# A change to a kernel

A Trainium2 kernel in raw Bass. Each change is traced through the code before it is run; then its result is given, and at the end why.

## The inputs

The reference program's inputs, by name, type and shape:

~~~text
x: float32 [32, 56, 128]
ctx_1024: float32 [32, 1500, 128]
L0_xattn_gamma: float32 [128]
L0_xattn_beta: float32 [128]
L1_xattn_Wqkv: float32 [128, 384]
L1_xattn_bqkv: float32 [384]
L1_xattn_Wos: float32 [128, 128]
L1_xattn_bos: float32 [128]
L1_xattn_Wq: float32 [128, 128]
L1_xattn_bq: float32 [128]
L1_xattn_Wkv: float32 [128, 256]
L1_xattn_bkv: float32 [256]
L1_xattn_Woc: float32 [128, 128]
L1_xattn_boc: float32 [128]
L1_xattn_W1: float32 [128, 512]
L1_xattn_b1: float32 [512]
L1_xattn_W2: float32 [512, 128]
L1_xattn_b2: float32 [128]
L2_xattn_Wq: float32 [128, 128]
L2_xattn_bq: float32 [128]
L2_xattn_Wk: float32 [128, 128]
L2_xattn_bk: float32 [128]
L2_xattn_Wv: float32 [128, 128]
L2_xattn_bv: float32 [128]
L2_xattn_W1: float32 [128, 128]
L2_xattn_b1: float32 [128]
L2_xattn_W2: float32 [128, 128]
L2_xattn_b2: float32 [128]
L2_xattn_W3: float32 [128, 128]
L2_xattn_b3: float32 [128]
L2_xattn_gamma: float32 [1]
L3_xattn_ln1_g: float32 [128]
L3_xattn_ln1_b: float32 [128]
L3_xattn_ln2_g: float32 [128]
L3_xattn_ln2_b: float32 [128]
L3_xattn_ln3_g: float32 [128]
L3_xattn_ln3_b: float32 [128]
L3_xattn_a1_wq: float32 [128, 128]
L3_xattn_a1_wk: float32 [128, 128]
L3_xattn_a1_wv: float32 [128, 128]
L3_xattn_a1_wo: float32 [128, 128]
L3_xattn_a1_bo: float32 [128]
L3_xattn_a2_wq: float32 [128, 128]
L3_xattn_a2_wk: float32 [128, 128]
L3_xattn_a2_wv: float32 [128, 128]
L3_xattn_a2_wo: float32 [128, 128]
L3_xattn_a2_bo: float32 [128]
L3_xattn_ff_w1: float32 [128, 1024]
L3_xattn_ff_b1: float32 [1024]
L3_xattn_ff_w2: float32 [512, 128]
L3_xattn_ff_b2: float32 [128]
L3_xattn_d_q1: float32 [1]
L3_xattn_d_k1: float32 [1]
L3_xattn_d_v1: float32 [1]
L3_xattn_d_w1: float32 [1]
L3_xattn_d_q2: float32 [1]
L3_xattn_d_k2: float32 [1]
L3_xattn_d_v2: float32 [1]
L3_xattn_d_w2: float32 [1]
~~~

## The kernel

This version passes the check below. Parts that the changes do not touch are left out, as marked.

~~~python
from contextlib import ExitStack
import concourse.bass as bass
from concourse import mybir
ALU = mybir.AluOpType
ACT = mybir.ActivationFunctionType
AX = mybir.AxisListType
F32 = mybir.dt.float32
F16 = mybir.dt.float16
BF16 = mybir.dt.bfloat16
B, NQ, NK, D = 32, 56, 1500, 128
H, DH = 16, 8
TOK = B * NQ
CH = 448
NCH = TOK // CH
KP, NJ = 125, 12
HQ = H * NQ
NT = HQ // 128
# ... lines 18 to 30 left out
def transfers(n, buffer, each=1, buffers=2):
    return (n - buffer) * (16 * each // buffers) + 16 * each
# ... lines 33 to 35 left out
def sweep(engine, step, lag, buffers=2, aside=None, total=B):
    for n in range(4):
        step(n, n % buffers, lambda k, n=n: k <= n)
    if aside:
        aside()
    with engine.Fori(4 // buffers, total // buffers) as i:
        for r in range(buffers):
            step(i * buffers + r, r, lambda k: k >= 0)
    for n in range(total, total + lag):
        step(n, n % buffers, lambda k, n=n: n - k < total)
# ... lines 46 to 53 left out
    def sem(name):
        sems.append(nc.alloc_semaphore(name=tag + name))
        return sems[-1]
# ... lines 57 to 63 left out
        sb, ps, sem = memory(nc, ctx, tag)
# ... lines 65 to 73 left out
        sb, ps, sem = memory(nc, ctx, tag)
# ... lines 75 to 111 left out
        for at in (0, 16, 48):
# ... lines 113 to 139 left out
def load_phase(nc, m, w):
    with ExitStack() as ctx:
        sb, ps, sem = memory(nc, ctx, "load_")
# ... lines 143 to 147 left out
        first, turned, copied, clipped, exped, small = (
            sem(s) for s in ("first", "turned", "copied", "clipped", "exped", "small"))
        with nc.Block() as block:
            @block.sync
            def _(sp):
                sp.dma_start(m.ident[:, :], w["ident"]).then_inc(first, 16)
# ... lines 154 to 167 left out
            def _(pe):
# ... lines 169 to 177 left out
                pe.transpose(pt[:, 4, 0:128], raw[:, 4, :], m.ident[:, :]).then_inc(turned, 1)
            @block.vector
            def _(dve):
# ... lines 181 to 194 left out
                dve.wait_ge(exped, 1)
# ... lines 196 to 198 left out
            def _(act):
                act.wait_ge(clipped, 1)
                act.activation(exps[:, :], neg[:, :], ACT.Exp).then_inc(exped, 1)
def linear_attention(nc, m, w, ctx_in, ctx_turned):
    with ExitStack() as ctx:
        sb, ps, sem = memory(nc, ctx, "l0_")
# ... lines 205 to 221 left out
        names = ("ones_set", "phis_ready", "halved", "quartered", "paired", "clipped", "exped", "phi_ready", "turned", "turned_copied",
                 "kv_done", "kv_copied", "ratio_done", "den_shifted", "den_inverted", "ratio_copied")
        (ones_set, phis_ready, halved, quartered, paired, clipped, exped, phi_ready, turned, turned_copied,
         kv_done, kv_copied, ratio_done, den_shifted, den_inverted, ratio_copied) = (sem(s) for s in names)
        beat = sem("beat")
        with nc.Block() as block:
            @block.sync
            def _(sp):
# ... lines 230 to 240 left out
                sweep(sp, step, 0, buffers=4, aside=load_weights)
                sp.wait_ge(weights_loaded, 16 * len(loads))
            @block.gpsimd
            def _(pool):
# ... lines 245 to 251 left out
                sweep(pool, step, 1, buffers=4)
# ... lines 253 to 255 left out
            def _(pe):
                pe.wait_ge(ones_set, 1)
                def step(n, r, live):
                    p = r % 2
                    if live(0):
                        pe.wait_ge(ctx_loaded[r], transfers(n, r, len(CN_PARTS), 4))
                        for j in range(NJ):
                            if j % 4 == 0 and live(1):
                                pe.wait_ge(turned_copied, 3 * n - 2 + j // 4)
                            last = pe.transpose(tp[:, j // 4, KP * (j % 4):KP * (j % 4) + KP], cn[r][:, j, :],
                                                m.ident[0:KP, 0:KP])
# ... lines 267 to 286 left out
                sweep(pe, step, 3, buffers=4)
            @block.vector
            def _(dve):
                def step(n, r, live):
                    p = r % 2
                    if live(4):
# ... lines 293 to 295 left out
                        dve.tensor_tensor(m.ratio[:, tokens(n - 4)], ndp[:, p, 0:NQ], inv[:, :], ALU.mult
                                          ).then_inc(ratio_copied, 1)
                    if live(1):
                        q = (r - 1) % 4
                        dve.wait_ge(exped, n)
# ... lines 301 to 305 left out
                    if live(2):
# ... lines 307 to 310 left out
                        dve.tensor_copy(kv[p][:, 1, :], kvp[:, p, D:D + 1].to_broadcast([128, D])
# ... lines 312 to 326 left out
                sweep(dve, step, 4, buffers=4)
            @block.scalar
            def _(act):
                def step(n, r, live):
# ... lines 331 to 335 left out
                    if live(0):
                        act.wait_ge(ctx_loaded[r], transfers(n, r, len(CN_PARTS), 4))
# ... lines 338 to 341 left out
                        act.activation(neg[p][:, :, :], neg[p][:, :, :], ACT.Exp, scale=-1.0).then_inc(exped, 1)
                        if live(2):
                            act.wait_ge(ctx_stored[p], transfers(n - 2, p))
# ... lines 345 to 348 left out
                sweep(act, step, 4, buffers=4)
class Norm:
    def __init__(self, sb, sem, tag, x, out, eps, gain=None, bias=None):
# ... lines 352 to 383 left out
def norm_dve(dve, m, nm, bank):
# ... lines 385 to 390 left out
    for c in range(NCH):
        dve.wait_ge(nm.spread, c + 1)
        dve.wait_ge(nm.centred, c + 1)
        if nm.gain is None:
            dve.tensor_tensor(nm.out[:, cols(c)], nm.centre[:, cols(c)], bank[:, 4 + c, 0:CH], ALU.mult
                              ).then_inc(nm.normed, 1)
        else:
            dve.wait_ge(nm.squared, c + 1)
            dve.scalar_tensor_tensor(out=nm.centre[:, cols(c)], in0=nm.centre[:, cols(c)], scalar=nm.gain[:, 0:1],
                                     in1=bank[:, 4 + c, 0:CH], op0=ALU.mult, op1=ALU.mult).then_inc(nm.scaled, 1)
def tokens_l0_l1(nc, m, w):
    with ExitStack() as ctx:
        sb, ps, sem = memory(nc, ctx, "t0_")
# ... lines 404 to 447 left out
def self_attention(nc, m):
    with ExitStack() as ctx:
        sb, ps, sem = memory(nc, ctx, "s1_")
# ... lines 451 to 455 left out
        kb = pair("kb", [128, 2, HQ])
        vs = pair("vs", [KK, 2, 2, D])
        top = sb("top", [128, H])
        shifted = sb("shifted", [128, HQ])
        e = pair("e", [128, HQ])
        total, inv = sb("total", [128, H]), sb("inv", [128, H])
        pr = pair("pr", [128, HQ])
        pt = pair("pt", [KK, HALF, 128])
        sp_ = ps("sp", [128, 4, BANK])
# ... lines 465 to 467 left out
        names = ("set_once", "q_copied", "h_doubled", "k_spread", "s_done", "top_ready", "s_shifted", "exped",
                 "summed", "inverted", "p_ready", "p_turned", "p_copied", "v_done", "v_ready", "o_done", "o_out")
        (set_once, q_copied, h_doubled, k_spread, s_done, top_ready, s_shifted, exped,
# ... lines 471 to 476 left out
        def spread(a):
            return a[:, :].rearrange("p (h o) -> p h o", o=1).to_broadcast([128, H, NQ])
# ... lines 479 to 482 left out
        with nc.Block() as block:
            @block.gpsimd
            def _(pool):
                for p in range(2):
                    pool.memset(ql[p][:, :], 0.0).then_inc(set_once, 1)
                def step(n, p, live):
                    if live(2):
                        pool.wait_ge(s_done, n - 1)
                    for b in range(2):
                        last = pool.tensor_tensor(
                            heads(kb[p][:, b, :]),
                            m.k[:, bass.ds((2 * n + b) * NQ, NQ)].rearrange("p (o q) -> p o q", o=1)
                            .to_broadcast([128, H, NQ]), spread(m.mask_head), ALU.mult)
                    last.then_inc(k_spread, 1)
                sweep(pool, step, 0, total=PAIRS)
            @block.tensor
            def _(pe):
                def step(n, p, live):
# ... lines 501 to 519 left out
                    if live(1):
                        pe.wait_ge(p_ready, n)
                        for j in range(HALF):
                            if j % 4 == 0 and live(2):
                                wait_apart(pe, p_copied, 2 * n - 3 + j // 4, beat)
                            last = pe.transpose(tp[0:KK, j // 4, 128 * (j % 4):128 * (j % 4) + 128],
                                                pr[1 - p][:, KK * j:KK * j + KK], m.ident[:, :])
# ... lines 527 to 542 left out
                sweep(pe, step, 2, total=PAIRS)
            @block.scalar
            def _(act):
                act.wait_ge(set_once, 2)
                def step(n, p, live):
# ... lines 548 to 554 left out
                    if live(0):
# ... lines 556 to 562 left out
                        act.activation(hs[p][:, :, :].rearrange("p b (o q) -> p b o q", o=2),
                                       m.h[:, pair_tokens(n)].rearrange("p (b o q) -> p b o q", b=2, o=1)
                                       .to_broadcast([128, 2, 2, NQ]), ACT.Copy).then_inc(h_doubled, 1)
                    if live(1):
# ... lines 567 to 569 left out
                        act.activation(e[1 - p][:, :], shifted[:, :], ACT.Exp, scale=SCALE).then_inc(exped, 1)
                sweep(act, step, 2, total=PAIRS)
            @block.vector
            def _(dve):
                def shift(n, p, live):
# ... lines 575 to 577 left out
                    dve.tensor_reduce(top[:, :].rearrange("p (a h) -> p a h", a=2), banks(p), AX.X, ALU.max,
                                      negate=True).then_inc(top_ready, 1)
                    dve.wait_ge(top_ready, n + 1)
                    if live(1):
                        dve.wait_ge(exped, n)
                    dve.tensor_tensor(by_bank(shifted[:, :]), banks(p),
                                      top[:, :].rearrange("p (a h o) -> p a h o", a=2, o=1)
                                      .to_broadcast([128, 2, HALF, NQ]), ALU.add).then_inc(s_shifted, 1)
                def lay_v(n, p, live):
# ... lines 587 to 589 left out
                    dve.tensor_tensor(vs[p][:, :, :, :],
                                      vp[0:KK, 0:2 * D].rearrange("p (b o c) -> p b o c", b=2, o=1)
                                      .to_broadcast([KK, 2, 2, D]),
                                      m.mask_pair[:, :].rearrange("p (o a c) -> p o a c", o=1, a=2)
                                      .to_broadcast([KK, 2, 2, D]), ALU.mult).then_inc(v_ready, 1)
                def weights(n, p, live):
                    dve.wait_ge(exped, n + 1)
# ... lines 597 to 604 left out
                    dve.tensor_tensor(heads(pr[p][:, :]), heads(e[p][:, :]), spread(inv), ALU.mult
# ... lines 606 to 616 left out
                sweep(dve, step, 2, total=PAIRS)
def quantised_self_attention(nc, m):
    with ExitStack() as ctx:
        sb, ps, sem = memory(nc, ctx, "s3_")
# ... lines 621 to 625 left out
        kb = pair("kb", [128, 2, HQ], BF16)
# ... lines 627 to 629 left out
        e = pair("e", [128, HQ])
        total, inv = sb("total", [128, H]), sb("inv", [128, H])
        pn = sb("pn", [128, HQ])
        pr = pair("pr", [128, HQ], BF16)
        pt = pair("pt", [KK, HALF, 128], BF16)
        sp_ = ps("sp", [128, 4, BANK])
# ... lines 636 to 638 left out
        names = ("set_once", "q_copied", "h_doubled", "k_spread", "s_done", "exped", "summed", "sum_scaled", "inverted",
                 "weighed", "p_ready", "p_turned", "p_copied", "v_done", "v_rounded", "v_clipped", "v_ready",
                 "o_done", "o_out")
        (set_once, q_copied, h_doubled, k_spread, s_done, exped, summed, sum_scaled, inverted,
# ... lines 643 to 649 left out
        def spread(a):
            return a[:, :].rearrange("p (h o) -> p h o", o=1).to_broadcast([128, H, NQ])
        with nc.Block() as block:
            @block.gpsimd
            def _(pool):
                for p in range(2):
                    pool.memset(ql[p][:, :], 0.0).then_inc(set_once, 1)
                def step(n, p, live):
# ... lines 658 to 661 left out
                    for b in range(2):
                        last = pool.tensor_tensor(
                            heads(kb[p][:, b, :]),
                            m.ki[:, bass.ds((2 * n + b) * NQ, NQ)].rearrange("p (o q) -> p o q", o=1)
                            .to_broadcast([128, H, NQ]), spread(m.mask_head), ALU.mult)
                    last.then_inc(k_spread, 1)
                sweep(pool, step, 0, total=PAIRS)
            @block.tensor
            def _(pe):
                def step(n, p, live):
                    if live(0):
                        pe.wait_ge(q_copied, n + 1)
                        pe.wait_ge(k_spread, n + 1)
                        if live(2):
                            pe.wait_ge(exped, n - 1)
# ... lines 677 to 712 left out
                sweep(pe, step, 2, total=PAIRS)
            @block.scalar
            def _(act):
                act.wait_ge(set_once, 2)
                def step(n, p, live):
                    if live(0):
# ... lines 719 to 725 left out
                        act.activation(hs[p][:, :, :].rearrange("p b (o q) -> p b o q", o=2),
                                       m.h[:, pair_tokens(n)].rearrange("p (b o q) -> p b o q", b=2, o=1)
                                       .to_broadcast([128, 2, 2, NQ]), ACT.Copy).then_inc(h_doubled, 1)
# ... lines 729 to 731 left out
                    if live(0):
# ... lines 733 to 735 left out
                        act.activation(e[p][:, :].rearrange("p (a k) -> p a k", a=2),
                                       sp_[:, 2 * p:2 * p + 2, 0:HALF * NQ], ACT.Exp,
                                       scale=m.alpha[:, 0:1]).then_inc(exped, 1)
# ... lines 739 to 743 left out
                sweep(act, step, 3, total=PAIRS)
            @block.vector
            def _(dve):
                def step(n, p, live):
                    if live(0):
                        dve.wait_ge(exped, n + 1)
# ... lines 750 to 756 left out
                    if live(0):
                        dve.wait_ge(summed, n + 1)
                        dve.tensor_scalar(total[:, :], total[:, :], m.delta[:, 3:4], None, ALU.mult
# ... lines 760 to 772 left out
                        for b in range(2):
                            last = dve.scalar_tensor_tensor(
                                out=vs[p][:, b, :, :], in0=vc[:, D * b:D * b + D].rearrange("p (o c) -> p o c", o=1)
                                .to_broadcast([KK, 2, D]), scalar=-128.0,
                                in1=m.mask_pair[:, :].rearrange("p (a c) -> p a c", a=2), op0=ALU.max, op1=ALU.mult)
# ... lines 778 to 781 left out
                        dve.tensor_tensor(heads(pn[:, :]), heads(e[p][:, :]), spread(inv), ALU.mult
# ... lines 783 to 788 left out
                sweep(dve, step, 1, total=PAIRS)
def tokens_l1_cross(nc, m, first_c1):
    with ExitStack() as ctx:
        sb, ps, sem = memory(nc, ctx, "t1_")
# ... lines 793 to 797 left out
        with nc.Block() as block:
# ... lines 799 to 802 left out
            def _(dve):
                dve.reduce_sum(m.l2bs[:, :], m.l2b[:, :], axis=AX.X).then_inc(small, 1)
                dve.reciprocal(m.rdelta[:, :], m.delta[:, :]).then_inc(small, 1)
                for a in range(2):
                    d = lambda k: m.delta[:, 4 * a + k:4 * a + k + 1]
                    dve.tensor_scalar(m.alpha[:, a:a + 1], d(0), d(1), SCALE, ALU.mult, ALU.mult).then_inc(small, 1)
                    dve.tensor_scalar(m.oscale[:, a:a + 1], d(2), d(3), None, ALU.mult).then_inc(small, 1)
                dve.tensor_scalar(m.bqm[:, :], m.bqs[:, :], m.mask_rows[:, 2:3], None, ALU.mult).then_inc(small, 1)
# ... lines 811 to 854 left out
def cross_attention(nc, m, ctx_turned, first_c1):
    with ExitStack() as ctx:
        sb, ps, sem = memory(nc, ctx, "c1_")
# ... lines 858 to 860 left out
        ct, ctx_loaded = first_c1.ct, first_c1.ct_loaded
        kh, kl = pair("kh", [128, W], F16), pair("kl", [128, W], F16)
        ks = pair("ks", [128, 4, W], F16)
        vx = pair("vx", [KP, NJ, 8, 32])
        qh = pair("qb", [128, HQ], F16)
        qs = pair("qs", [128, HQ // 2], F16)
        e = sb("e", [KP, 2 * GROUP, HQ])
        kf = sb("kf", [128, 3, 500])
        topt = sb("topt", [NT, 128], F16)
        part = sb("part", [128, NT, 3])
        top = sb("top", [128, NT])
        masked = sb("masked", [128, 3, NQ])
        stp = ps("stp", [128, 4, BANK])
# ... lines 874 to 885 stand in the diff
        SCORE_AT = 2
        WEIGH_AT = {7: (2, 0), 10: (2, 1), 1: (3, 2), 4: (3, 3)}
        GATHER_AT = 5
        SETS = 6
        ones_set = sem("ones_set")
        beat = sem("beat")
        with nc.Block() as block:
            @block.sync
            def _(sp):
                sp.wait_ge(set_once, SETS)
                def load(n, p):
                    sp.dma_start(ct[p][:, :], ctx_turned[bass.ds(n, 1)].rearrange("o d k -> (o d) k")
                                 ).then_inc(ctx_loaded[p], 16)
                def step(n, p, live):
# ... lines 900 to 918 stand in the diff
                            sp.wait_ge(ones_set, 2)
                        if live(3):
                            wait_apart(sp, scored, NJ * (n - 2), beat)
                        sp.wait_ge(k_high, 3 * n)
                        for at in (0, 16):
                            for half in (0, 64):
                                for g in range(4):
                                    sp.dma_start(ks[r][half + at:half + at + 16, g, 0:NK],
                                                 kh[r][half + 16 * g:half + 16 * g + 16, 0:NK]
                                                 ).then_inc(stacked[r], 16)
                        sp.wait_ge(k_low, 3 * n)
                        for half in (0, 64):
                            for g in range(4):
# ... lines 932 to 938 stand in the diff
                    pool.memset(kh[p][:, NK:W], 0.0).then_inc(set_once, 1)
# ... lines 940 to 945 stand in the diff
                                       m.qst[:, :, tokens(a)].rearrange("p g (o q) -> p g o q", o=1)
                                       .to_broadcast([128, 4, 2, NQ]),
                                       m.mask_rows[:, 0:2].rearrange("p (o h u) -> p o h u", o=1, u=1)
                                       .to_broadcast([128, 4, 2, NQ]), ALU.mult).then_inc(qs_spread, 1)
                def split_keys(n, p, k, live):
                    c = slice(500 * k, 500 * k + 500)
                    if k == 0 and live(2):
                        pool.wait_ge(stacked[p], transfers(n - 2, p, 24))
                        pool.wait_ge(piece_max, PIECES * (n - 1))
                    wait_apart(pool, k_evicted, 3 * n + k + 1, beat)
# ... lines 956 to 966 stand in the diff
                                           .to_broadcast([128, H, NQ]),
                                           m.mask_head[:, :].rearrange("p (h o) -> p h o", o=1)
# ... lines 969 to 974 stand in the diff
                def project_k(n, p, k, live):
                    if k == 0:
                        pe.wait_ge(ctx_loaded[p], transfers(n, p))
                        if live(2):
                            pe.wait_ge(v_laid, 3 * n - 3)
                            pe.wait_ge(top_copied, n - 1)
                        elif live(1):
                            pe.wait_ge(k_evicted, 3 * n)
                    else:
                        pe.wait_ge(k_evicted, 3 * n + k)
                    pe.matmul(pp[:, 0:500], m.wkv[:, 0:D], ct[p][:, 500 * k:500 * k + 500], start=True, stop=True
                              ).then_inc(k_done, 1)
                def project_v(a, p, k, more):
                    if k:
                        pe.wait_ge(v_laid, 3 * a + k)
                    elif more:
# ... lines 991 to 998 left out
                def piece(a, p, s, first):
                    if s == 0:
                        pe.wait_ge(k_high, 3 * a + 3)
                        pe.wait_ge(qh_spread, a + 1)
                    if s >= 2 or not first:
                        pe.wait_ge(piece_max, PIECES * a + s - 1)
                    pe.matmul(mxp[:, (PIECES * p + s) % 2, 0:500], qh[p][:, 128 * (s // 3):128 * (s // 3) + 128],
                              kh[p][:, 500 * (s % 3):500 * (s % 3) + 500], start=True, stop=True
                              ).then_inc(piece_done, 1)
                def score(a, p, j, first):
                    if j == 0:
                        if first:
                            pe.wait_ge(set_once, SETS)
# ... lines 1012 to 1018 stand in the diff
                        for half in range(2):
                            r = 64 * half
                            last = pe.matmul(stp[:, 2 * (j % 2) + half, 112 * g:112 * g + 112],
                                             ks[p][r:r + 64, g, KP * j:KP * j + 128],
                                             qs[p][r:r + 64, 112 * g:112 * g + 112], start=True, stop=True,
                                             tile_position=(r, 0))
                    last.then_inc(scored, 1)
                def weigh(a, p, k, first):
                    pe.wait_ge(exped, NJ * a + GROUP * (k + 1))
                    if k == 0:
                        pe.wait_ge(v_laid, 3 * a + 3)
                        if not first:
                            pe.wait_ge(o_masked, 2 * a)
                    for j in range(GROUP * k, GROUP * (k + 1)):
                        for g in range(8):
                            q = 32 * (g % 4)
                            h, width, c = (3 * g, 3 * NQ, 0) if g < 4 else (8 + g, NQ, 3 * NQ)
                            last = pe.matmul(pvp[q:q + 32, c:c + width], vx[p][:, j, g, :],
                                             e[:, j % (2 * GROUP), NQ * h:NQ * h + width], start=(j == 0 and g < 4),
                                             stop=j == NJ - 1, tile_position=(0, q), skip_group_check=True)
                        last.then_inc(weighed, 1)
                def step(n, p, live):
                    for s in range(NJ):
# ... lines 1042 to 1049 left out
                        if live(1) and s == NJ - 1:
                            pe.wait_ge(top_ready, n)
                            pe.wait_ge(v_laid, 3 * n)
                            pe.transpose(pp[0:NT, 0:128], top[:, :], m.ident[:, :]).then_inc(top_turned, 1)
# ... lines 1054 to 1061 left out
                sweep(pe, step, 3)
            @block.scalar
            def _(act):
                def exponentials(a, j, later):
                    act.wait_ge(scored, NJ * a + j + 1)
                    if j >= 2 * GROUP or later:
                        act.wait_ge(weighed, NJ * a + j + 1 - 2 * GROUP)
                    act.activation(e[:, j % (2 * GROUP), :].rearrange("p (a c) -> p a c", a=2),
                                   stp[0:KP, 2 * (j % 2):2 * (j % 2) + 2, 0:448], ACT.Exp, scale=SCALE
                                   ).then_inc(exped, 1)
                def step(n, p, live):
                    for j in range(NJ):
                        if live(0) and j in K_SLOTS:
                            k = K_SLOTS.index(j)
                            if live(1):
                                act.wait_ge(k_low, 3 * n - 2 + k)
# ... lines 1078 to 1097 left out
                sweep(act, step, 3)
            @block.vector
            def _(dve):
                for p in range(2):
                    dve.memset(ks[p][:, :, :], 1.0).then_inc(ones_set, 1)
                def gather(a, live3):
# ... lines 1104 to 1106 left out
                    dve.tensor_tensor(masked[:, :, :], pvp[:, 0:3 * NQ].rearrange("p (h q) -> p h q", h=3),
                                      m.mask_triple[:, :].rearrange("p (h o) -> p h o", o=1)
                                      .to_broadcast([128, 3, NQ]), ALU.mult).then_inc(o_masked, 1)
                    dve.tensor_copy(m.rb[:, tokens(a)], pvp[:, 3 * NQ:4 * NQ]).then_inc(o_masked, 1)
                    dve.wait_ge(o_masked, 2 * a + 1)
                    dve.reduce_sum(m.ra[:, tokens(a)], masked[:, :, :].rearrange("p h q -> p q h"), axis=AX.X
                                   ).then_inc(o_out, 1)
                def piece(a, p, s, first):
                    dve.wait_ge(piece_done, PIECES * a + s + 1)
                    if s == 0 and not first:
                        dve.wait_ge(top_ready, a)
                    dve.reduce_max(part[:, s // 3, s % 3:s % 3 + 1], mxp[:, (PIECES * p + s) % 2, 0:500], axis=AX.X
                                   ).then_inc(piece_max, 1)
                def step(n, p, live):
                    for j in range(NJ):
                        if j == GATHER_AT and live(3):
                            gather(n - 3, live(4))
# ... lines 1124 to 1130 stand in the diff
                        if live(1) and 2 * j + 1 < PIECES:
                            piece(n - 1, 1 - p, 2 * j + 1, not live(2))
                        if live(1) and 2 * j <= PIECES - 1 < 2 * j + 2:
                            dve.wait_ge(piece_max, PIECES * n)
                            if live(2):
                                dve.wait_ge(top_turned, n - 1)
                            dve.tensor_reduce(top[:, :], part[:, :, :], AX.X, ALU.max, negate=True
                                              ).then_inc(top_ready, 1)
                sweep(dve, step, 3)
def tokens_l1_l2(nc, m, first_f2):
    with ExitStack() as ctx:
        sb, ps, sem = memory(nc, ctx, "t2_")
        bank = ps("bank", [128, 8, BANK])
# ... lines 1144 to 1152 left out
        with nc.Block() as block:
# ... lines 1154 to 1158 left out
            def _(dve):
# ... lines 1160 to 1163 left out
                for c in range(NCH):
                    for k, part in enumerate((m.ra, m.rb)):
                        dve.wait_ge(spread, 2 * c + k + 1)
                        dve.tensor_tensor(part[:, cols(c)], part[:, cols(c)], bank[:, 4 * k + c, 0:CH], ALU.mult
# ... lines 1168 to 1248 left out
def full_attention(nc, m, ctx_in, ctx_turned, first_f2):
    with ExitStack() as ctx:
        sb, ps, sem = memory(nc, ctx, "f2_")
# ... lines 1252 to 1266 left out
        on = sb("on", [ROWS, D])
        sp_ = ps("sp", [128, 3, BANK])
# ... lines 1269 to 1272 left out
        names = ("set_once", "q_copied", "bk_done", "s_done", "max_ready", "top_ready", "shift_ready",
                 "exped", "summed", "inverted", "p_turned", "p_copied", "o_done", "o_copied", "o_turned", "o_out")
        (set_once, q_copied, bk_done, s_done, max_ready, top_ready, shift_ready,
         exped, summed, inverted, p_turned, p_copied, o_done, o_copied, o_turned, o_out) = (sem(s) for s in names)
# ... lines 1277 to 1281 left out
        with nc.Block() as block:
            @block.sync
            def _(sp):
# ... lines 1285 to 1298 left out
                sweep(sp, step, 1, total=PAIRS)
# ... lines 1300 to 1304 left out
            def _(pe):
                def turn(a, p, live):
                    for k in range(3):
# ... lines 1308 to 1311 left out
                        for j in range(4 * k, 4 * k + 4):
                            last = pe.transpose(tp[0:KP, (3 * p + k) % 2, ROWS * (j % 4):ROWS * (j % 4) + ROWS],
                                                e[p][:, KP * j:KP * j + KP], m.ident[:, :])
                        last.then_inc(p_turned, 1)
                def step(n, p, live):
                    if live(0):
# ... lines 1318 to 1322 left out
                        pe.wait_ge(ct_loaded[p], transfers(n, p, 2))
                        for k in range(3):
                            if live(1):
                                pe.wait_ge(exped, 3 * n - 2 + k)
# ... lines 1327 to 1331 left out
                    if live(2):
# ... lines 1333 to 1335 left out
                        pe.wait_ge(cn_loaded[p], transfers(n - 2, p, 4))
# ... lines 1337 to 1341 left out
                    if live(1):
                        pe.wait_ge(exped, 3 * n)
                        turn(n - 1, 1 - p, live)
                    if live(2):
# ... lines 1346 to 1348 left out
                        pe.transpose(up[:, 0:ROWS], on[:, :], m.ident[:, :]).then_inc(o_turned, 1)
                sweep(pe, step, 2, total=PAIRS)
            @block.scalar
            def _(act):
                act.wait_ge(set_once, 2)
                def step(n, p, live):
# ... lines 1355 to 1361 left out
                    if live(1):
# ... lines 1363 to 1366 left out
                        for k in range(3):
                            act.activation(e[1 - p][:, 500 * k:500 * k + 500], sp_[:, k, 0:500], ACT.Exp,
                                           bias=shift[:, 0:1], accum_out=sums[1 - p][:, k:k + 1]).then_inc(exped, 1)
# ... lines 1370 to 1375 left out
                sweep(act, step, 1, total=PAIRS)
            @block.vector
            def _(dve):
                def step(n, p, live):
                    if live(0):
# ... lines 1381 to 1386 left out
                        if live(1):
                            dve.wait_ge(top_ready, n)
# ... lines 1389 to 1393 left out
                        dve.tensor_tensor(top[:, :], bkp[:, 0:1], part[:, 3:4], ALU.add).then_inc(top_ready, 1)
                        dve.wait_ge(top_ready, n + 1)
                        if live(1):
                            dve.wait_ge(exped, 3 * n)
                        dve.tensor_tensor(shift[:, :], bkp[:, 0:1], top[:, :], ALU.subtract
                                          ).then_inc(shift_ready, 1)
                    if live(2):
# ... lines 1401 to 1404 left out
                        dve.tensor_scalar(on[:, :], op[:, 0:D], inv[p][:, 0:1], None, ALU.mult).then_inc(o_copied, 1)
                    if live(0):
                        dve.wait_ge(exped, 3 * n + 3)
# ... lines 1408 to 1418 left out
                sweep(dve, step, 2, total=PAIRS)
# ... lines 1420 to 1423 left out
def tokens_l2_l3(nc, m):
    with ExitStack() as ctx:
        sb, ps, sem = memory(nc, ctx, "t3_")
# ... lines 1427 to 1435 left out
        with nc.Block() as block:
# ... lines 1437 to 1471 left out
            def _(dve):
                dve.tensor_copy(m.ident_bf[:, :], m.ident[:, :])
                dve.tensor_copy(m.ident_h[:, :], m.ident[:, :])
# ... lines 1475 to 1478 left out
                for c in range(NCH):
                    dve.wait_ge(gated, c + 1)
                    dve.wait_ge(out_ready, c + 1)
                    dve.tensor_tensor(gate[:, cols(c)], gate[:, cols(c)], out[:, cols(c)], ALU.mult
                                      ).then_inc(mixed, 1)
                    dve.wait_ge(mixed, c + 1)
                    dve.scalar_tensor_tensor(out=m.x[:, cols(c)], in0=gate[:, cols(c)], scalar=m.l2gamma[:, 0:1],
                                             in1=m.x[:, cols(c)], op0=ALU.mult, op1=ALU.add).then_inc(x_ready, 1)
# ... lines 1487 to 1493 left out
def tokens_l3_cross(nc, m, first_c3):
    with ExitStack() as ctx:
        sb, ps, sem = memory(nc, ctx, "t4_")
# ... lines 1497 to 1501 left out
        with nc.Block() as block:
# ... lines 1503 to 1524 left out
            def _(dve):
                for c in range(NCH):
                    dve.tensor_scalar(m.att[:, cols(c)], m.att[:, cols(c)], m.oscale[:, 0:1], None, ALU.mult
# ... lines 1528 to 1537 left out
def quantised_cross_attention(nc, m, ctx_turned, first_c3):
    with ExitStack() as ctx:
        sb, ps, sem = memory(nc, ctx, "c3_")
# ... lines 1541 to 1547 left out
        USED_BACK = [4 if t >= E_BUFFERS else NT if t == 3 else 3 for t in range(NT)]
# ... lines 1549 to 1553 left out
        qb = pair("qb", [128, HQ], BF16)
        e = [sb(f"e{t}", [128, NK]) for t in range(E_BUFFERS)]
        ph = [sb(f"ph{t}", [128, W], F16) for t in range(E_BUFFERS)]
        half = sb("half", [128, NT, 2])
        total, inv = sb("total", [128, NT]), sb("inv", [128, NT])
        pt = pair("pt", [KP, NJ, HQ], BF16)
        masked = sb("masked", [128, 4, NQ])
        sp_ = ps("sp", [128, 4, BANK])
# ... lines 1562 to 1564 left out
        names = ("set_once", "proj_done", "proj_rounded", "proj_clamped", "proj_ready", "q_spread",
                 "s_done", "exped", "totalled", "inverted", "p_ready", "p_turned", "p_copied", "weighed", "o_masked",
                 "o_out")
        (set_once, proj_done, proj_rounded, proj_clamped, proj_ready, q_spread,
         s_done, exped, totalled, inverted, p_ready, p_turned, p_copied, weighed, o_masked,
         o_out) = (sem(s) for s in names)
        beat = sem("beat")
        with nc.Block() as block:
            @block.sync
            def _(sp):
# ... lines 1575 to 1579 left out
                sweep(sp, step, 0)
            @block.gpsimd
            def _(pool):
                for t in range(E_BUFFERS):
                    pool.memset(ph[t][:, NK:W], 0.0).then_inc(set_once, 1)
                def clip(n, p, k, live):
                    i = 6 * n + k
                    rows, width = (128, 500) if k < 3 else (KP, 512)
# ... lines 1588 to 1590 left out
                    pool.tensor_scalar(clamped[k % 2][0:rows, 0:width], rounded[k % 2][0:rows, 0:width],
                                       ROUND + 127.0, ROUND - 128.0, ALU.min, ALU.max).then_inc(proj_clamped, 1)
                    if k < 3 and live(2):
                        pool.wait_ge(s_done, 2 * NT * (n - 1))
# ... lines 1595 to 1599 left out
                    pool.tensor_scalar(out, clamped[k % 2][0:rows, 0:width], -ROUND, 1.0, ALU.add, ALU.mult
                                       ).then_inc(proj_ready, 1)
                def step(n, p, live):
                    if live(0):
                        if live(2):
                            pool.wait_ge(s_done, 2 * NT * (n - 1))
                        pool.tensor_tensor(qb[p][:, :].rearrange("p (h q) -> p h q", h=H),
                                           m.qi[:, tokens(n)].rearrange("p (o q) -> p o q", o=1)
                                           .to_broadcast([128, H, NQ]),
                                           m.mask_head[:, :].rearrange("p (h o) -> p h o", o=1)
                                           .to_broadcast([128, H, NQ]), ALU.mult).then_inc(q_spread, 1)
                    for t in range(NT):
                        if live(1):
                            i = NT * (n - 1) + t
                            wait_apart(pool, exped, 2 * i + 2, beat)
                            pool.tensor_scalar(total[:, t:t + 1], half[:, t, 0:1], half[:, t, 1:2], m.delta[:, 7:8],
                                               ALU.add, ALU.mult).then_inc(totalled, 1)
                        if live(0) and t in PROJECT:
                            clip(n, p, PROJECT.index(t), live)
                sweep(pool, step, 1)
            @block.tensor
            def _(pe):
                pe.wait_ge(set_once, E_BUFFERS)
                def project(n, p, k, live):
                    if k == 0:
                        pe.wait_ge(ctx_loaded[p], transfers(n, p))
# ... lines 1626 to 1636 left out
                def score(a, p, t, h, first):
# ... lines 1638 to 1640 left out
                    if t or not first:
                        pe.wait_ge(exped, 2 * NT * a + 2 * t + h - 1)
# ... lines 1643 to 1647 left out
                def turn(a, p, t, h, first):
                    if h == 0:
                        pe.wait_ge(p_ready, NT * a + t + 1)
                    if not (first and t == 0):
                        pe.wait_ge(p_copied, 2 * (NT * a + t) + h - 1)
# ... lines 1653 to 1657 left out
                def weigh(a, p, j, first):
                    if j == 0:
                        pe.wait_ge(p_copied, 2 * NT * (a + 1))
# ... lines 1661 to 1668 left out
                def step(n, p, live):
                    for t in range(NT):
                        for h in range(2):
                            if live(1):
                                score(n - 1, 1 - p, t, h, not live(2))
                            if t < TURN_LAG and live(2):
                                turn(n - 2, p, NT - TURN_LAG + t, h, False)
# ... lines 1676 to 1682 left out
                sweep(pe, step, 2)
            @block.scalar
            def _(act):
                def step(n, p, live):
                    for t in range(NT):
                        if live(1):
                            i = NT * (n - 1) + t
                            if t >= E_BUFFERS or live(2):
                                act.wait_ge(p_ready, i - USED_BACK[t] + 1)
                            for h in range(2):
                                act.wait_ge(s_done, 2 * i + h + 1)
                                act.activation(e[t % E_BUFFERS][:, HALF * h:HALF * h + HALF]
                                               .rearrange("p (k c) -> p k c", k=2),
                                               sp_[:, 2 * h:2 * h + 2, 0:375], ACT.Exp, scale=m.alpha[:, 1:2],
                                               accum_out=half[:, t, h:h + 1]).then_inc(exped, 1)
                        if live(0) and t in PROJECT:
# ... lines 1699 to 1703 left out
                            rows, width, d = (128, 500, 5) if k < 3 else (KP, 512, 6)
                            act.activation(rounded[k % 2][0:rows, 0:width], pp[0:rows, 0:width], ACT.Identity,
                                           bias=m.round[0:rows, 0:1], scale=m.rdelta[0:rows, d:d + 1]
                                           ).then_inc(proj_rounded, 1)
                sweep(act, step, 1)
            @block.vector
            def _(dve):
                dve.wait_ge(set_once, E_BUFFERS)
                def copy_turned(a, p, t, h):
                    dve.wait_ge(p_turned, 2 * (NT * a + t) + h + 1)
# ... lines 1714 to 1716 left out
                def invert(a, t):
                    i = NT * a + t
                    dve.wait_ge(totalled, i + 1)
                    dve.reciprocal(inv[:, t:t + 1], total[:, t:t + 1]).then_inc(inverted, 1)
                def weights(a, t, first):
                    i = NT * a + t
# ... lines 1723 to 1725 left out
                    dve.tensor_scalar(ph[t % E_BUFFERS][:, 0:NK], e[t % E_BUFFERS][:, :], inv[:, t:t + 1], HALF_ROUND,
                                      ALU.mult, ALU.add).then_inc(p_ready, 1)
                def step(n, p, live):
                    for t in range(NT):
                        if t == 0:
                            made = live(2)
                            item = (n - 2, NT - 1)
# ... lines 1733 to 1737 left out
                        for h in range(2):
                            if t < TURN_LAG and live(2):
                                copy_turned(n - 2, p, NT - TURN_LAG + t, h)
# ... lines 1741 to 1748 left out
                    if live(2):
# ... lines 1750 to 1752 left out
                        dve.tensor_tensor(masked[:, :, :], op[:, 0:224].rearrange("p (h q) -> p h q", h=4),
                                          m.mask_quad[:, :].rearrange("p (h o) -> p h o", o=1)
                                          .to_broadcast([128, 4, NQ]), ALU.mult).then_inc(o_masked, 1)
# ... lines 1756 to 1758 left out
                sweep(dve, step, 2)
def tokens_l3_end(nc, m, out_dram):
    with ExitStack() as ctx:
        sb, ps, sem = memory(nc, ctx, "t5_")
# ... lines 1763 to 1772 left out
        with nc.Block() as block:
            @block.tensor
            def _(pe):
# ... lines 1776 to 1802 left out
                for t in range(NTILE):
# ... lines 1804 to 1809 left out
                    last = pe.transpose(bank[:, 6 + t // 4 % 2, 128 * (t % 4):128 * (t % 4) + 128],
                                        m.x[:, 128 * t:128 * t + 128], m.ident[:, :])
# ... lines 1812 to 1824 left out
            def _(dve):
# ... lines 1826 to 1834 left out
                for u in range(NU):
# ... lines 1836 to 1840 left out
                    dve.scalar_tensor_tensor(out=hid[:, u % 2, :], in0=bank[:, u % 2, 0:CH],
                                             scalar=m.ffb1[:, f:f + 1], in1=gel[:, u % 2, :], op0=ALU.add,
                                             op1=ALU.mult).then_inc(hid_ready, 1)
# ... lines 1844 to 1872 left out
        m.ident, m.ident_bf, m.ident_h = sb("ident_", [128, 128]), sb("ident_bf", [128, 128], BF16), sb(
            "ident_h", [128, 128], F16)
# ... lines 1875 to 1981 left out
~~~

## The check

Each version is built for the chip and then run in the instruction-level simulator with its race detector on. The run must end, and the outputs must be finite and agree with the reference within bounds. A version can fail by a data race, a semaphore race, a deadlock, NaN or inf, wrong values, a read of memory that it has not written, or a refusal by the build. The simulator fills memory that was never written with NaN and refuses most reads of bytes that still belong to an earlier tile.

## Change 1, to the kernel above

~~~diff
--- before.py
+++ after.py
@@ -874,12 +874,12 @@
         mxp = ps("mxp", [128, 2, BANK])
         pvp = ps("pvp", [128, BANK])
         pp = ps("pp", [128, BANK])
-        stacked, shift_sent = ([sem(f"{s}{p}") for p in range(2)] for s in ("stacked", "shift_sent"))
+        stacked = [sem(f"stacked{p}") for p in range(2)]
         names = ("set_once", "k_done", "k_evicted", "k_high", "k_low", "v_done", "v_laid", "qh_spread",
-                 "qs_spread", "piece_done", "piece_max", "top_ready", "top_turned", "top_copied", "scored", "exped",
+                 "qs_spread", "piece_done", "piece_max", "top_ready", "top_turned", "top_copied", "shift_laid", "scored", "exped",
                  "weighed", "o_masked", "o_out")
         (set_once, k_done, k_evicted, k_high, k_low, v_done, v_laid, qh_spread,
-         qs_spread, piece_done, piece_max, top_ready, top_turned, top_copied, scored, exped,
+         qs_spread, piece_done, piece_max, top_ready, top_turned, top_copied, shift_laid, scored, exped,
          weighed, o_masked, o_out) = (sem(s) for s in names)
         PIECES = 3 * NT
         K_SLOTS, V_SLOTS = (2, 3, 5), (6, 8, 9)
@@ -900,19 +900,6 @@
                     if live(0) and live(2):
                         sp.wait_ge(v_done, 3 * n - 3)
                         load(n, p)
-                    if live(2):
-                        sp.wait_ge(qs_spread, n - 1)
-                        sp.wait_ge(top_copied, n - 1)
-                        for t in range(NT):
-                            for c in (0, 64):
-                                at = 128 * t + c
-                                row, at = (32, at) if at < HQ // 2 else (96, at - HQ // 2)
-                                if t == NT // 2:
-                                    sp.dma_start(qs[p][row:row + 1, at:at + 64], topt[t:t + 1, c:c + 64]
-                                                 ).then_inc(shift_sent[p], 16)
-                                elif c == 0:
-                                    sp.dma_start(qs[p][row:row + 1, at:at + 128], topt[t:t + 1, :]
-                                                 ).then_inc(shift_sent[p], 16)
                     if live(1):
                         r = 1 - p
                         if not live(2):
@@ -932,7 +919,7 @@
                                 sp.dma_start(ks[r][half + 48:half + 64, g, 0:NK],
                                              kl[r][half + 16 * g:half + 16 * g + 16, 0:NK]
                                              ).then_inc(stacked[r], 16)
-                sweep(sp, step, 2)
+                sweep(sp, step, 1)
             @block.gpsimd
             def _(pool):
                 for p in range(2):
@@ -940,6 +927,8 @@
                     pool.memset(vx[p][:, :, 0:4, 3 * DH:32], 1.0).then_inc(set_once, 1)
                     pool.memset(vx[p][:, :, 4:8, DH:32], 1.0).then_inc(set_once, 1)
                 def spread_queries(a, p, live):
+                    if live(2):
+                        pool.wait_ge(shift_laid, 2 * a)
                     if live(3):
                         pool.wait_ge(scored, NJ * (a - 1))
                     pool.tensor_tensor(qs[p][:, :].rearrange("p (g h q) -> p g h q", g=4, h=2),
@@ -956,11 +945,28 @@
                     pool.tensor_scalar(kh[p][:, c], kf[:, k, :], 1.0, 0.0, ALU.mult, ALU.add).then_inc(k_high, 1)
                     pool.wait_ge(k_high, 3 * n + k + 1)
                     pool.tensor_tensor(kl[p][:, c], kf[:, k, :], kh[p][:, c], ALU.subtract).then_inc(k_low, 1)
+                def lay_shift(a, p, more):
+                    def product(row, at, t, tiles, c, width):
+                        return pool.tensor_tensor(
+                            qs[p][row:row + NT, at:at + tiles * width].rearrange("p (t c) -> p t c", t=tiles),
+                            topt[:, c:c + width].rearrange("p (o c) -> p o c", o=1).to_broadcast([NT, tiles, width]),
+                            m.ident[0:NT, t:t + tiles].rearrange("p (t o) -> p t o", o=1)
+                            .to_broadcast([NT, tiles, width]), ALU.mult)
+                    pool.wait_ge(qs_spread, a + 1)
+                    if more:
+                        pool.wait_ge(k_low, 3 * a + 6)
+                    pool.wait_ge(top_copied, a + 1)
+                    product(32, 0, 0, 3, 0, 128)
+                    product(32, 384, 3, 1, 0, 64).then_inc(shift_laid, 1)
+                    pool.wait_ge(shift_laid, 2 * a + 1)
+                    product(96, 0, 3, 1, 64, 64)
+                    product(96, 64, 4, 3, 0, 128).then_inc(shift_laid, 1)
                 def step(n, p, live):
                     if live(1):
                         spread_queries(n - 1, 1 - p, live)
                     if live(0):
                         if live(2):
+                            pool.wait_ge(shift_laid, 2 * n - 2)
                             pool.wait_ge(piece_max, PIECES * (n - 1))
                         pool.tensor_tensor(qh[p][:, :].rearrange("p (h q) -> p h q", h=H),
                                            m.qh[:, tokens(n)].rearrange("p (o q) -> p o q", o=1)
@@ -969,6 +975,8 @@
                                            .to_broadcast([128, H, NQ]), ALU.mult).then_inc(qh_spread, 1)
                         for k in range(3):
                             split_keys(n, p, k, live)
+                    if live(1):
+                        lay_shift(n - 1, 1 - p, live(0))
                 sweep(pool, step, 1)
             @block.tensor
             def _(pe):
@@ -1012,7 +1020,7 @@
                             pe.wait_ge(ones_set, 2)
                         pe.wait_ge(stacked[p], transfers(a, p, 24))
                         pe.wait_ge(qs_spread, a + 1)
-                        pe.wait_ge(shift_sent[p], transfers(a, p, 8))
+                        pe.wait_ge(shift_laid, 2 * a + 2)
                     if j >= 2 or not first:
                         pe.wait_ge(exped, NJ * a + j - 1)
                     for g in range(4):
@@ -1124,7 +1132,7 @@
                         if live(1) and j == NJ - 1:
                             dve.wait_ge(top_turned, n)
                             if live(2):
-                                dve.wait_ge(shift_sent[p], transfers(n - 2, p, 8))
+                                dve.wait_ge(shift_laid, 2 * n - 2)
                             dve.tensor_copy(topt[:, :], pp[0:NT, 0:128]).then_inc(top_copied, 1)
                         if live(1) and 2 * j < PIECES:
                             piece(n - 1, 1 - p, 2 * j, not live(2))
~~~

### Trace

1. Inventory, in diff order.
- Semaphores: the pair `shift_sent` is removed and the single `shift_laid` is added.
- SP: the block that sent `topt` rows into `qs[p]` rows 32 and 96 is removed, with its waits on `qs_spread` and `top_copied`. The sweep lag goes from 2 to 1.
- Pool `spread_queries`: adds a wait `shift_laid >= 2*a`.
- Pool `lay_shift`: new, four `tensor_tensor` products from `topt` and `m.ident` into `qs[p]`, with two increments of `shift_laid`.
- Pool `step`: adds a wait `shift_laid >= 2*n - 2` before the `qh` write, and calls `lay_shift(n - 1, 1 - p, live(0))` last.
- PE `score`: now waits `shift_laid >= 2*a + 2`.
- DVE `topt` copy: now waits `shift_laid >= 2*n - 2`.

2. Do the columns match? NT = 896/128 = 7, and `qs` has 448 columns. The old code put tiles 0, 1, 2 in row 32 at 0, 128, 256. The first half of tile 3 went to 384, and its second half to row 96 at 0. Tiles 4, 5, 6 went to 64, 192, 320. The new calls write `(32, 0, 0, 3, 0, 128)`: columns 0..383; `(32, 384, 3, 1, 0, 64)`: 384..447; `(96, 0, 3, 1, 64, 64)`: 0..63; `(96, 64, 4, 3, 0, 128)`: 64..447. Each column is covered once and takes the same tile.

3. Is the sum right when seven rows are written instead of one? Row 32+i at tile t holds `topt[i, c] * ident[i, t]`, which is `topt[t, c]` for i = t and 0 otherwise. The matmul contracts rows r..r+63 against `ks`. DVE sets `ks` to 1.0, and SP writes offsets 0..15, 16..31 and 48..63 of each half. Offsets 32..47 therefore stay 1.0, so rows 32..38 and 96..102 add exactly `topt[t, c]`. Multiplication by 1.0 is exact in fp32, and both `topt` and `qs` are F16, so no rounding is added. Rows 39..47 keep what `spread_queries` writes, as before.

4. Are the operands legal? The outputs are `[7, tiles, width]` at partitions 32 and 96, and the inputs are at partition 0, all in SBUF. The Trainium skill bars Pool only from PSUM, and none is touched. The partition comes from dim 0 alone and later dims step along the row. `topt` is `[7, 128]` F16 and `ident` is F32; mixed inputs of this kind already appear in the `kl` subtraction. The broadcasts give `[7,3,128]` or `[7,1,64]`, equal to the outputs. The Trainium skill does not say that input and output of a Pool instruction must share a start partition; this remains a small build risk.

5. Does Pool order the mask spread and the products? The Trainium skill's GPSIMD page warns that consecutive Pool instructions do not act as a barrier between the cores. `spread_queries` writes all of `qs[p]` and increments `qs_spread`; `lay_shift` starts with `pool.wait_ge(qs_spread, a + 1)`. Products one and two touch disjoint columns, as do three and four, and rows 32.. and 96.. are apart. None reads another's output.

6. Do the unsignalled first and third products count as finished when `shift_laid` rises? Each is followed on the same queue by the signalled one, over the same partitions, hence the same rows for each core. Each core goes through its instructions in order, and completion of the later one needs the cores' writes drained. That covers the earlier product.

7. Can different increments meet one wait on `shift_laid`? Only Pool increments it. For a = 0 the values are 1 and then 2, with `wait_ge(shift_laid, 1)` between. Before a = 1's increments, `spread_queries(1)` at n = 2 waits for 2. For a middle trip n = 10, a = 9: `spread_queries` waits for 18, then the values are 19 and 20. The last, n = 32, a = 31: waits for 62, then 63 and 64. The increments form a chain, so every threshold has one cause.

8. Is `topt` safe on both sides? The products read it after `top_copied >= a + 1`, which the DVE copy increments. At step n DVE overwrites it after `shift_laid >= 2n - 2`, covering items through n - 2. At n = 2 this is 2, the end of item 0. At n = 1 there is no earlier reader. At n = 32 it is 62, item 30. Nothing else is exposed.

9. Is `qs[p]` safe against PE? `score(a)` waits for `shift_laid >= 2a + 2`, and `qs_spread >= a + 1` stays. The next writer of the same slot is `spread_queries(a + 2)`, which waits `scored >= NJ*(a + 1)`, so all scores of item a have ended. For a = 2 at n = 3, `live(3)` is true and the threshold is 12, item 0 scored. For a = 0, 1 the slots have no previous reader.

10. Could the late `lay_shift` close a cycle? At step n Pool finishes `qh`(n) and the three key splits, then needs `top_copied >= n`. That comes from DVE step n, j = 11, after PE's transpose at s = 11, after the maxima at j = 10. These pieces use `kh` and `qh` of item n - 1, which Pool finished in step n - 1. PE during step n scores item n - 2 from slot 2, needing `shift_laid = 2n - 2`, given at the end of Pool step n - 1. ACT's exponentials and the V slots rest on that same earlier value. DVE's new wait is also 2n - 2. None of these asks for Pool's step n shift.

11. Does Pool then hold up its next keys in a circle? `split_keys(n + 1)` needs ACT evictions, which follow `project_k(n + 1)`. That waits `top_copied >= n`, the same event that releases `lay_shift(n - 1)`. The next `spread_queries(n)` waits for scores of item n - 2, whose last slots run at PE step n + 1, slots 0 and 1. Those slots' pieces need `kh`(n) and `qh`(n), finished before the lay. No cycle appears.

12. Edges: at n = 1, `more` is true, so `k_low >= 6`, which splits 0 and 1 give. At n = 31, a = 30, the value is 96, given by the split of item 31. At n = 32, `live(0)` is false and the wait is omitted. With B = 32 no wait asks for a missing split.

13. What did SP lose with the removed waits? Its `ct` load still has `v_done >= 3n - 3`. The stacking still has `scored >= NJ*(n - 2)`, `k_high` and `k_low`. The slot r last held item n - 3, scored by that value. Its deepest work is now `live(1)`, so lag 1 reaches item 31 at n = 32.

14. Left-out PE, ACT and DVE lines might name `shift_sent`, but all its printed uses are replaced; unseen lines are not judged. One semaphore fewer is allocated, and no buffer is added.

15. Weighing: no fault was found in values, order or progress. The riskiest new access is the Pool write of `qs[p]` rows 32..38 and 96..102 between the mask spread and PE's read. It is closed by `pool.wait_ge(qs_spread, a + 1)` and `pe.wait_ge(shift_laid, 2 * a + 2)`. The remaining doubt is a builder rule on the partition offset between input and output. The forecast is a pass.

Verdict before the run: it passes the check (chance of passing: 86 in 100).

### Result

The version passed the check. It also gave the right result on a Trainium2 chip.

## Why change 1 passed

A near version failed with a data race:

~~~text
RaceCondition: Serialization hazard (Pool instruction with Q7 core 0 writing SBUF partitions 96-111 then Pool instruction with Q7 core 6 writing SBUF partitions 96-111): the earlier instruction is Pool instruction #108 and engine Pool is only synchronized with Pool instructions through #106 when the current instruction issues; two Q7 cores both reading, or both writing, the same 16 SBUF partitions at the same time can corrupt data and hang the Pool engine (seen on trn2 hardware). Make the Pool engine wait for the earlier instruction's completion before it issues the current one.
Earlier instruction:
[cut]
~~~

From that version to this one:

~~~diff
--- before.py
+++ after.py
@@ -928,4 +928,6 @@
                     pool.memset(vx[p][:, :, 4:8, DH:32], 1.0).then_inc(set_once, 1)
                 def spread_queries(a, p, live):
+                    if live(2):
+                        pool.wait_ge(shift_laid, 2 * a)
                     if live(3):
                         pool.wait_ge(scored, NJ * (a - 1))
~~~

The place most easily broken is Pool's step boundary. `lay_shift` ends with products starting at partition 96; in these, core 0 serves partitions 96-111, since cores count from the operand's start partition. The next Pool work is `spread_queries`, whose `qs` write spans all 128 partitions, so core 6 serves 96-111. The buffers differ, yet the message's rule forbids two cores both writing the same 16 partitions at once. The Trainium skill's GPSIMD page supplies the other half: consecutive Pool instructions are no barrier between cores.

`pool.wait_ge(shift_laid, 2 * a)` closes it. Item a - 1 ends at 2a, so at n = 2, a = 1 it waits for 2, and at n = 32 for 62. At n = 1 nothing was laid yet.

The near version lacks only these two lines. Its message shows core 0, then core 6, writing 96-111, with Pool synchronized through #106. Instruction #108 is likely the last product and the later one likely `spread_queries`; the message is cut. The equal wait `2 * n - 2` before `qh` comes after that write, too late.

The opposite boundary is held by `pool.wait_ge(qs_spread, a + 1)` and, after the key splits, `pool.wait_ge(k_low, 3 * a + 6)`.

The trace in hindsight. The forecast was right. Steps 2, 3 and 7 to 12 carried it: columns, sum, reuse and progress. The real hazard was not reached. Step 5 applied the page's warning only to reads of another core's output and overlapping bytes, and step 7 used the deciding wait `shift_laid >= 2*a` only to chain increments. Step 15 named the mask spread to PE path as riskiest. The run settles step 4's doubt over differing start partitions for this build, and step 14's over a leftover `shift_sent`. Steps 10 and 11 leaned on partly printed PE slot code, and step 3 on unprinted contents of `m.qst`.

To carry over. When Pool compute instructions with different start partitions are added, map each one's cores to physical partitions and check for a completion wait or an explicit drain between any two, neighbours or not, where two cores would both read or both write the same 16 partitions, even in different buffers.
